# A change to a kernel

A Trainium2 kernel in raw Bass. Each change is traced through the code before it is run; then its result is given, and at the end why.

## The inputs

From the reference program:

~~~python
kernel_name = 'mk_prb_d1_jaxref_r4_65ac6d'
_drawn_inputs = setup_inputs
def setup_inputs(seed: int=0):
    np.random.seed(seed)
    _w = jnp.asarray
    def _L0_attn_setup():
        import jax, jax.numpy as jnp
        import numpy as np
        HEADS = 8
        DIM_HEAD = 64
        SCALE = DIM_HEAD ** (-0.5)
        key = jax.random.key(seed)
        k1, k2, k3 = jax.random.split(key, 3)
        B, N, D = (2, 512, 256)
        dim_inner = HEADS * DIM_HEAD
        x = jax.random.normal(k1, (B, N, D), dtype=jnp.float32)
        W_qkv = jax.random.normal(k2, (6 * dim_inner, D), dtype=jnp.float32) * 0.02
        W_out = jax.random.normal(k3, (D, dim_inner), dtype=jnp.float32) * 0.02
        return {'x': x, 'W_qkv': W_qkv, 'W_out': W_out}
    _L0_attn_in = _L0_attn_setup()
    def _L0_ffn_setup():
        import jax, jax.numpy as jnp
        import numpy as np
        DIM = 256
        HIDDEN = 768
        SCALE = 1.0 / 127.0
        def _dequant(w_int, dtype):
            return w_int.astype(dtype) * jnp.asarray(SCALE, dtype)
        key = jax.random.key(seed)
        k_x, k_g, k_u, k_d = jax.random.split(key, 4)
        x = jax.random.normal(k_x, (4, 512, DIM), dtype=jnp.float32)
        w_gate = jax.random.randint(k_g, (HIDDEN, DIM), -127, 128, dtype=jnp.int32)
        w_up = jax.random.randint(k_u, (HIDDEN, DIM), -127, 128, dtype=jnp.int32)
        w_down = jax.random.randint(k_d, (DIM, HIDDEN), -127, 128, dtype=jnp.int32)
        return {'x': x, 'w_gate': w_gate, 'w_up': w_up, 'w_down': w_down}
    _L0_ffn_in = _L0_ffn_setup()
    _d = {'L0_attn_x': _L0_attn_in['x'], 'L0_attn_W_qkv': _L0_attn_in['W_qkv'], 'L0_attn_W_out': _L0_attn_in['W_out'], 'L0_ffn_w_gate': _L0_ffn_in['w_gate'], 'L0_ffn_w_up': _L0_ffn_in['w_up'], 'L0_ffn_w_down': _L0_ffn_in['w_down']}
    _x0 = _d['L0_attn_x']
    _d['L0_attn_x'] = jax.random.normal(jax.random.fold_in(jax.random.key(seed), 1), (8, 512, 256), dtype=_x0.dtype)
    del _x0
    return _d
def setup_inputs(seed=0):
    import zlib
    import numpy as np
    out = dict(_drawn_inputs(seed))
    spreads = {}
    factors = {'L0_attn_W_qkv': 58.509, 'L0_attn_W_out': 57.19}
    for name, (base, spread) in spreads.items():
        noise = np.random.default_rng([zlib.crc32(name.encode()), seed]).standard_normal(out[name].shape)
        drawn = base * np.exp(spread * noise) if base else spread * noise
        out[name] = jnp.asarray(drawn.astype(out[name].dtype))
    for name, factor in factors.items():
        out[name] = (out[name] * factor).astype(out[name].dtype)
    return out
~~~

## The kernel

This version passes the check below. Parts that the changes do not touch are left out, as marked.

~~~python
import numpy as np
import concourse.bass as bass
from concourse import mybir
from contextlib import ExitStack
F32 = mybir.dt.float32
F32R = mybir.dt.float32r
I32 = mybir.dt.int32
ALU = mybir.AluOpType
ACT = mybir.ActivationFunctionType
P = 128
BATCH, SEQ, DIM = 8, 512, 256
HEADS, DH = 8, 64
INNER = HEADS * DH
HIDDEN = 768
KD = DIM // P
TT = SEQ // P
HT = HIDDEN // P
OT = INNER // P
PAIRS = HEADS // 2
EPS = 1e-5
QU, KU, VU, QC, KC, VC = range(6)
W_ORDER = (QU, KU, VU, VC, QC, KC)
TRI = 1280
# ... lines 24 to 26 left out
HIGH, LOW = 0, 1
# ... lines 28 to 35 left out
class Shared:
    def __init__(self, nc, ctx):
        def sb(name, shape, dt):
            return ctx.enter_context(nc.sbuf_tensor(name, shape, dt))
        self.ident = sb("ident", [P, P], F32)
        self.minus_half = sb("minus_half", [P, TT], F32)
        self.xb = sb("xb", [P, TT, DIM], F32)
# ... lines 43 to 51 left out
        size = 2 * KD * HIDDEN
        self.gate_w = words[:, 0:size].rearrange("p (a k h) -> p a k h", a=2, k=KD)
        self.up_w = words[:, size:2 * size].rearrange("p (a k h) -> p a k h", a=2, k=KD)
        self.down_w = words[:, 2 * size:3 * size].rearrange("p (a m d) -> p a m d", a=2, m=HT)
        self.out_w = words[:, 3 * size:3 * size + 2 * OT * DIM].rearrange("p (a m d) -> p a m d", a=2, m=OT)
class LayerNorm:
    def __init__(self, nc, ctx, tag, sh, first, ticks):
        self.sh, self.first, self.ticks = sh, first, ticks
        self.loaded, self.stats_done, self.agg_done, self.var_done, self.rstd_done, self.done = (
            ctx.enter_context(nc.semaphore(f"{tag}_{name}"))
# ... lines 62 to 66 left out
        sh, nth = self.sh, b - self.first + 1
# ... lines 68 to 84 left out
        sh = self.sh
# ... lines 86 to 91 left out
def prologue(nc, x, W_qkv, sh):
    ctx = ExitStack()
    with ctx:
        def sem(name):
            return ctx.enter_context(nc.semaphore(name))
        raw = ctx.enter_context(nc.sbuf_tensor("w_raw", [P, KD, 6 * INNER], F32))
# ... lines 98 to 105 left out
        norm = LayerNorm(nc, ctx, "w", sh, 0, ticks)
# ... lines 107 to 123 left out
        def _(pe):
            pe.wait_ge(ident_ready, 1)
            pe.wait_ge(norm.done, 1)
# ... lines 127 to 132 left out
        def _(act):
            for n, t in enumerate(W_ORDER):
                if n == 2:
                    for c in range(KD):
                        act.wait_ge(x_turned, c + 1)
                        act.activation(sh.xT[:, HIGH, c, :], x_banks[c][:, :], ACT.Copy).then_inc(x_high_done, 1)
                cols = slice(t * INNER, (t + 1) * INNER)
                act.wait_ge(loaded[t], 16)
                act.activation(sh.W[:, HIGH, :, cols], raw[:, :, cols], ACT.Copy,
                               scale=KC_FACTOR if t == KC else 1.0).then_inc(high_done, 1)
        @block.vector
        def _(dve):
            norm.take_stats(dve, 0)
            norm.scale(dve, 0)
            for n, t in enumerate(W_ORDER):
# ... lines 148 to 153 left out
                dve.wait_ge(high_done, n + 1)
                dve.scalar_tensor_tensor(sh.W[:, LOW, :, cols], raw[:, :, cols], KC_FACTOR if t == KC else 1.0,
                                         sh.W[:, HIGH, :, cols].bitcast(F32), ALU.mult, ALU.subtract)
FIRST, MIDDLE, LAST = range(3)
BANKS = 8
STEPS = PAIRS
# ... lines 160 to 169 stand in the diff
    g = step - LAG.get(kind, 0)
    if kind in ("proj", "V"):
        return step < LAST_G
    if kind == "XT":
        return step % STEPS == 2
    return 0 <= g <= LAST_G and (step <= LAST_G or kind in ("O", "Sc", "PT"))
def bank_history():
    held, before = {}, {}
# ... lines 178 to 190 left out
def attention(nc, x, w_gate, w_up, w_down, W_out, sh, heads_out):
    ctx = ExitStack()
    with ctx:
        def sb(name, shape, dt):
            return ctx.enter_context(nc.sbuf_tensor(name, shape, dt))
        def sem(name):
            return ctx.enter_context(nc.semaphore(name))
        ident, xb, xT = sh.ident, sh.xb, sh.xT
        qu_s = sb("qu_s", [P, 2, SEQ], F32R)
        ku_s = sb("ku_s", [P, 2, SEQ], F32R)
        vu_s = sb("vu_s", [P, 2, SEQ], F32R)
        qc_s = sb("qc_s", [P, 2, 2, SEQ], F32R)
        kc_s = sb("kc_s", [P, 2, 2, SEQ], F32R)
        v_s = sb("v_s", [P, 2, TT, 4, 2, DH], F32R)
        L_s = sb("L_s", [P, 2, 2, TRI], F32R)
# ... lines 206 to 212 stand in the diff
        inv = sb("inv", [P, 2, 4], F32)
# ... lines 214 to 227 stand in the diff
        o_filled = sem("o_filled")
        proj_filled = sem("proj_filled")
        v_filled = sem("v_filled")
        scores_filled = sem("scores_filled")
        xT_filled = sem("xT_filled")
        Su_filled = sem("Su_filled")
        PT_filled = sem("PT_filled")
        xT_high = sem("xT_high")
        xT_low = sem("xT_low")
        proj_high = sem("proj_high")
        proj_low = sem("proj_low")
        v_high = sem("v_high")
        v_low = sem("v_low")
# ... lines 241 to 243 left out
        L_ready = sem("L_ready")
# ... lines 245 to 253 left out
        prob_ready = sem("prob_ready")
# ... lines 255 to 259 left out
        w_loaded = [sem(f"w_loaded{i}") for i in range(4)]
        made_float = sem("made_float")
        low_max_taken = sem("low_max_taken")
        low_max_gathered = sem("low_max_gathered")
        largest_taken = sem("largest_taken")
        w_high = sem("w_high")
        w_low = sem("w_low")
        ticks = sem("ticks")
        ln = LayerNorm(nc, ctx, "a", sh, 1, ticks)
        def bank(kind, n):
            banks = BANKS_OF[kind, n]
            both = double[banks[0] // 2]
            return both if len(banks) == 2 else both[:, banks[0] % 2, :]
        def wait_before(eng, signal, value):
            eng.wait_ge(signal, value)
            eng.sem_inc(ticks, 1)
        def proj_count(g, t):
            return g * 5 + PROJ_ORDER.index(t) + 1
        def after(g, j):
            return g * 3 + j + 1
# ... lines 280 to 308 left out
        def _(sp):
            def load_weight(n, tile, src):
                sp.dma_start(tile.rearrange("p (n d) -> p n d", d=src.shape[1]), src.rearrange("(n p) d -> p n d", p=P)) \
                  .then_inc(w_loaded[n], 16)
            def store_o(g, par):
                sp.wait_ge(o_copied, 2 * g + 2)
                sp.sem_inc(ticks, 1)
                sp.dma_start(heads_out[bass.ds(g * P, P), :], o_s[:, par, :]).then_inc(o_stored[par], 16)
            def step(part, b, q, g, back1, back2, ahead):
                if q == 0:
                    if part != FIRST:
# ... lines 320 to 339 stand in the diff
        @block.gpsimd
        def _(pool):
            def mask_silu(g, j):
                wait_before(pool, silu_done, after(g, j))
                first, n = [(WIDE[4] + 384, 1), (WIDE[3] + 256, 2), (WIDE[2] + 128, 1)][j]
                v = gate[:, :, first:first + n * P].rearrange("p h (n c) -> p h n c", n=n)
                pool.affine_select(out=v, in_=v, compare_op=ALU.is_ge, fill=MASKED, base=0,
                                   pattern=[[0, 2], [0, n], [-1, P]], channel_multiplier=1).then_inc(silu_masked, 1)
            def mask_tanh(g, j):
                wait_before(pool, tanh_done, after(g, j))
# ... lines 350 to 353 left out
            def mask_T(g, j):
                wait_before(pool, T_low, after(g, j))
# ... lines 356 to 360 left out
            def norm(g, j):
                wait_before(pool, inv_done, after(g, j))
                for h in range(2):
                    for w in ROWS[j]:
                        v = prob[:, h, WIDE[w]:WIDE[w] + w * P]
                        last = pool.tensor_scalar(v, v, inv[:, h, w - 1:w], None, ALU.mult)
                last.then_inc(prob_ready, 1)
            def step(part, b, q, g, back1, back2, ahead):
# ... lines 369 to 388 stand in the diff
                at = g if isinstance(g, int) else STEPS + g_in(g, b)
                for old, m, back in BEFORE[kind, n, at]:
                    if not (old == "V" and kind == "V"):
                        pe.wait_ge(*emptied(old, m, g - back, b if old != "XT" else b - turns_back(at, back)))
                return bank(kind, n)
# ... lines 394 to 405 left out
            def project_into(out, t, p):
                cols = slice(t * INNER + p * P, t * INNER + (p + 1) * P)
                n = 0
                for k in range(KD):
                    for a, c in PRODUCTS:
                        last = pe.matmul(out, sh.W[:, a, k, cols], xT[:, c, k, :], start=(n == 0), stop=(n == 3 * KD - 1))
                        n += 1
                last.then_inc(proj_filled, 1)
            def project(part, b, q, g, t):
                project_into(take_bank(part, b, g, "proj", t)[:, :], t, (q + 1) % PAIRS)
            def values_into(out, half, two):
# ... lines 417 to 426 left out
            def look_ahead(part, b, g, j):
                if j == 0:
                    pe.wait_ge(proj_low, proj_count(g, KU))
# ... lines 430 to 438 left out
            def term1(part, b, q, g, j):
                if j == 0:
                    pe.wait_ge(proj_low, proj_count(g, QC))
# ... lines 442 to 450 left out
            def scores(part, b, q, g, j):
                if j == 0:
                    pe.wait_ge(proj_low, proj_count(g - 1, KC))
                par = (q - 1) % 2
# ... lines 455 to 463 left out
            def sum_up(part, b, g, j):
                if j == 0:
                    pe.wait_ge(T_ready, after(g, 2))
                    pe.wait_ge(L_ready, after(g, 2))
# ... lines 468 to 476 left out
                                                 start=(J == I and n == 0), stop=(J == 0 and n == 2))
                last.then_inc(Su_filled, 1)
            def turn_row(out, h, w):
                K = TT - w
                for I in range(K, TT):
# ... lines 482 to 499 stand in the diff
                    slot = (2 * (q - 2) + h) % HEADS
                    pe.wait_ge(PT_low, after(g - 2, 1 + h))
                    for K in range(TT):
                        at = WIDE[TT - K]
                        for c in (HIGH, LOW):
                            last = pe.matmul(both[:, h, K * P:SEQ], v_s[:, slot // 4, K, slot % 4, :, :],
                                             PT_s[:, h, c, at:at + (TT - K) * P],
                                             start=(K == 0 and c == HIGH), stop=(K == TT - 1 and c == LOW))
# ... lines 508 to 553 stand in the diff
            def high_xT(part, b):
                for k in range(KD):
                    act.wait_ge(xT_filled, b * KD + k + 1)
                    act.activation(xT[:, HIGH, k, :], bank("XT", 0)[:, k, :], ACT.Copy).then_inc(xT_high, 1)
            def high_proj(g, t, par):
                dst = {KU: ku_s[:, HIGH, :], VU: vu_s[:, HIGH, :], KC: kc_s[:, par, HIGH, :],
                       QU: qu_s[:, HIGH, :], QC: qc_s[:, par, HIGH, :]}[t]
                act.wait_ge(proj_filled, proj_count(g, t))
                act.activation(dst, bank("proj", t)[:, :], ACT.Copy).then_inc(proj_high, 1)
            def high_values(n, half, two):
                act.wait_ge(v_filled, n)
                act.activation(v_s[:, half, 2 * two:2 * two + 2, :, HIGH, :],
                               bank("V", 0).rearrange("p (n h c) -> p n h c", n=2, h=4), ACT.Copy).then_inc(v_high, 1)
# ... lines 567 to 574 stand in the diff
                c, n = GROUP[j]
                act.wait_ge(T_filled, after(g, j))
                if j == 0 and not (isinstance(g, int) and g == 0):
                    act.wait_ge(Su_filled, after(g - 1, 2))
                act.activation(T_s[:, :, HIGH, c:c + n], bank("T", j)[:, :, 0:n], ACT.Copy).then_inc(T_high, 1)
            def high_L(g, j):
                c, n = GROUP[j]
                act.wait_ge(tanh_masked, after(g, j))
                act.activation(L_s[:, :, HIGH, c:c + n], tanh_l[:, :, c:c + n], ACT.Copy, bias=1.0).then_inc(L_high, 1)
            def gate_of(g, j):
                c, n = GROUP[j]
                if not (isinstance(g, int) and g == 0):
                    act.wait_ge(scores_emptied, after(g - 1, j))
                act.wait_ge(Su_filled, after(g, j))
                act.activation(gate[:, :, c:c + n], bank("Su", j)[:, :, 0:n], ACT.Tanh, scale=SU_SCALE) \
                   .then_inc(gate_done, 1)
            def exp_of(g, j):
                act.wait_ge(scores_emptied, after(g, j))
                for h in range(2):
                    for w in ROWS[j]:
                        v = prob[:, h, WIDE[w]:WIDE[w] + w * P]
                        last = act.activation(v, v, ACT.Exp, bias=least[:, h, w - 1:w], scale=-1.0,
                                              accum_out=total[:, h, w - 1:w])
                last.then_inc(exp_done, 1)
            def high_PT(g, n):
                act.wait_ge(PT_filled, after(g, n))
                if n == 1:
                    src = bank("PT", 1).rearrange("p (h c) -> p h c", h=2)
                    act.activation(PT_s[:, :, HIGH, 1024:TRI], src, ACT.Copy).then_inc(PT_high, 1)
                else:
                    src = bank("PT", n)[:, :, :].rearrange("p n c -> p (n c)")
                    act.activation(PT_s[:, n // 2, HIGH, 0:1024], src, ACT.Copy).then_inc(PT_high, 1)
            def copy_o_low(g):
                act.wait_ge(o_filled, 2 * g + 2)
                if not (isinstance(g, int) and g == 0):
# ... lines 610 to 652 stand in the diff
            for t in PROJ_ORDER:
                high_proj(0, t, 0)
# ... lines 655 to 669 stand in the diff
            def low_xT(b):
                for k in range(KD):
                    dve.wait_ge(xT_high, b * KD + k + 1)
                    dve.tensor_tensor(xT[:, LOW, k, :], bank("XT", 0)[:, k, :], xT[:, HIGH, k, :].bitcast(F32),
                                      ALU.subtract).then_inc(xT_low, 1)
            def low_proj(g, t, par):
                tile = {KU: ku_s[:, :, :], VU: vu_s[:, :, :], KC: kc_s[:, par, :, :], QU: qu_s[:, :, :],
                        QC: qc_s[:, par, :, :]}[t]
                dve.wait_ge(proj_high, proj_count(g, t))
                dve.tensor_tensor(tile[:, LOW, :], bank("proj", t)[:, :], tile[:, HIGH, :].bitcast(F32),
                                  ALU.subtract).then_inc(proj_low, 1)
            def low_values(n, half, two):
                dve.wait_ge(v_high, n)
                dve.tensor_tensor(v_s[:, half, 2 * two:2 * two + 2, :, LOW, :],
                                  bank("V", 0).rearrange("p (n h c) -> p n h c", n=2, h=4),
                                  v_s[:, half, 2 * two:2 * two + 2, :, HIGH, :].bitcast(F32), ALU.subtract) \
# ... lines 686 to 704 stand in the diff
                c, n = GROUP[j]
                dve.wait_ge(L_high, after(g, j))
                dve.scalar_tensor_tensor(L_s[:, :, LOW, c:c + n], tanh_l[:, :, c:c + n], 1.0,
                                         L_s[:, :, HIGH, c:c + n].bitcast(F32), ALU.add, ALU.subtract) \
                   .then_inc(L_ready, 1)
            def low_T(g, j):
                c, n = GROUP[j]
                dve.wait_ge(T_high, after(g, j))
                dve.tensor_tensor(T_s[:, :, LOW, c:c + n], bank("T", j)[:, :, 0:n],
                                  T_s[:, :, HIGH, c:c + n].bitcast(F32), ALU.subtract).then_inc(T_low, 1)
            def silu_of(g, j):
                c, n = GROUP[j]
                dve.wait_ge(gate_done, after(g, j))
                dve.scalar_tensor_tensor(gate[:, :, c:c + n], gate[:, :, c:c + n], 1.0, bank("Su", j)[:, :, 0:n],
                                         ALU.add, ALU.mult).then_inc(silu_done, 1)
# ... lines 720 to 727 stand in the diff
                        last = dve.tensor_tensor_reduce(prob[:, h, WIDE[w]:WIDE[w] + w * P],
                                                        bank("Sc", j)[:, h, at:at + w * P],
                                                        gate[:, h, WIDE[w]:WIDE[w] + w * P], SU_SCALE, NO_SCORE,
                                                        ALU.add, ALU.min, least[:, h, w - 1:w])
                last.then_inc(scores_emptied, 1)
            def inverse(g, j):
                for h in range(2):
                    for i, w in enumerate(ROWS[j]):
                        if h == 0 and i == 0:
                            dve.wait_ge(exp_done, after(g, j))
                        last = dve.reciprocal(inv[:, h, w - 1:w], total[:, h, w - 1:w])
                last.then_inc(inv_done, 1)
            def low_PT(g, n):
                dve.wait_ge(PT_high, after(g, n))
# ... lines 742 to 748 left out
            def sum_o(g, par):
                if not (isinstance(g, int) and g < 2):
                    dve.wait_ge(o_stored[par], (g // 2) * 16 if isinstance(g, int) else stored_before(g))
# ... lines 752 to 754 left out
                    dve.tensor_tensor(o_s[rows, par, :], bank("O", 0)[0:DH, h, :], o_low[:, h, :], ALU.add) \
# ... lines 756 to 759 left out
            def norm(g, j):
                wait_before(dve, inv_done, after(g, j))
                for h in range(2):
                    for w in ROWS[j]:
                        v = prob[:, h, WIDE[w]:WIDE[w] + w * P]
                        last = dve.tensor_scalar(v, v, inv[:, h, w - 1:w], None, ALU.mult)
                last.then_inc(prob_ready, 1)
# ... lines 767 to 827 stand in the diff
            inverse(LAST_G, 0)
            norm(LAST_G, 0)
            minus_scores(LAST_G, 2)
            inverse(LAST_G, 1)
# ... lines 832 to 843 stand in the diff
    with ctx:
        def sb(name, shape, dt):
            return ctx.enter_context(nc.sbuf_tensor(name, shape, dt))
        def sem(name):
            return ctx.enter_context(nc.semaphore(name))
        xb, xT = sh.xb, sh.xT
# ... lines 850 to 855 left out
        def pb(name):
            return ctx.enter_context(nc.psum_tensor(name, [P, 512], F32))
# ... lines 858 to 860 left out
        XT = [pb(f"f_XT{i}") for i in range(2)]
# ... lines 862 to 865 left out
        xT_low = sem("f_xT_low")
# ... lines 867 to 879 left out
        norm = LayerNorm(nc, ctx, "f", sh, 1, ticks)
# ... lines 881 to 887 left out
        def _(sp):
            def rows(t, b, n):
                return t[bass.ds(b * n, n), :]
            def store_y(b):
                sp.wait_ge(y_done, 2 * b + 2)
                sp.sem_inc(ticks, 1)
                sp.dma_start(rows(out, b, SEQ).rearrange("(n p) d -> p n d", p=P), y_s[:, :, :]).then_inc(y_stored, 16)
            def load_o(b):
                sp.dma_start(o_in[:, :, :], rows(heads_out, b, INNER).rearrange("(n p) d -> p n d", p=P)).then_inc(o_loaded, 16)
            def program(b, part):
                if part == FIRST:
                    load_o(0)
                if part != LAST:
                    if part != FIRST:
                        sp.wait_ge(xT_low, b * KD)
# ... lines 903 to 1107 left out
        sh = Shared(nc, ctx)
# ... lines 1109 to 1126 left out
~~~

## The check

Each version is built for the chip and then run in the instruction-level simulator with its race detector on. The run must end, and the outputs must be finite and agree with the reference within bounds. A version can fail by a data race, a semaphore race, a deadlock, NaN or inf, wrong values, a read of memory that it has not written, or a refusal by the build. The simulator fills memory that was never written with NaN and refuses most reads of bytes that still belong to an earlier tile. The race detector takes semaphore waits and drains, with what follows from them, as order. Queue order serves between TensorE's matmuls and transposes, except in the row-tile case below; on another engine it does not order a compute instruction's write after an earlier compute instruction's read, whatever the distance. It also counts as data races, when nothing orders them, two engines on one PSUM bank and 32-partition quadrant, reads included; two matmuls from different row tiles of one tiling mode into one bank and quadrant; and two Pool instructions in which different Q7 cores both read or both write the same 16 partitions, the cores being counted from each operand's start partition. A wait on an engine's compute instruction covers its earlier compute instructions. Most reads of SBUF or PSUM bytes last written under another tensor's name are refused, padding included.

## Change 1, to the kernel above

~~~diff
--- before.py
+++ after.py
@@ -160,10 +160,10 @@
 LAST_G = BATCH * PAIRS - 1
 PROJ_ORDER = [QU, KU, VU, QC, KC]
 TURNS = [("L", 0, (0, 1)), ("L", 1, (2, 3)), ("L", 2, (4, 5)), ("T", 0, (6, 7)), ("T", 1, (0, 1)), ("T", 2, (2, 3)),
-         ("proj", QU, (4,)), ("proj", KU, (5,)), ("O", 0, (6, 7)), ("proj", VU, (0,)), ("V", 0, (1,)),
-         ("Sc", 0, (2, 3)), ("Sc", 1, (4, 5)), ("Sc", 2, (6, 7)), ("proj", QC, (0,)), ("proj", KC, (1,)),
-         ("XT", 0, (2, 3)), ("Su", 0, (4, 5)), ("Su", 1, (6, 7)), ("PT", 0, (0, 1)), ("PT", 1, (2,)),
-         ("PT", 2, (4, 5)), ("Su", 2, (6, 7))]
+         ("O", 0, (4, 5)), ("proj", QU, (6,)), ("proj", KU, (7,)), ("Sc", 0, (0, 1)), ("Sc", 1, (2, 3)),
+         ("Sc", 2, (4, 5)), ("proj", VU, (6,)), ("V", 0, (7,)), ("proj", QC, (0,)), ("proj", KC, (1,)),
+         ("XT", 0, (2, 3)), ("Su", 0, (4, 5)), ("Su", 1, (6, 7)), ("Su", 2, (0, 1)), ("PT", 0, (2, 3)),
+         ("PT", 1, (4,)), ("PT", 2, (6, 7))]
 BANKS_OF = {(kind, n): banks for kind, n, banks in TURNS}
 LAG = {"O": 2, "Sc": 1, "PT": 1, "proj": -1, "V": 0, "XT": 0}
 def there(kind, step):
@@ -206,7 +206,7 @@
         T_s = sb("T_s", [P, 2, 2, TRI], F32R)
         gate = sb("gate", [P, 2, TRI], F32)
         prob = sb("prob", [P, 2, TRI], F32)
-        tanh_l = prob
+        tanh_l = sb("tanh_l", [P, 2, TRI], F32)
         PT_s = sb("PT_s", [P, 2, 2, TRI], F32R)
         least = sb("least", [P, 2, 4], F32)
         total = sb("total", [P, 2, 4], F32)
@@ -214,14 +214,14 @@
         o_low = sb("o_low", [DH, 2, SEQ], F32)
         o_s = sb("o_s", [P, 2, SEQ], F32)
         size = KD * HIDDEN
-        int_gate = sb("int_gate", [P, size], I32)
-        int_up = sb("int_up", [P, size], I32)
-        raw_out = xb[:, :, :].rearrange("p n c -> p (n c)")
+        raw = tanh_l[:, :, :].rearrange("p h c -> p (h c)")
+        raw_int = raw[:, 0:size]
+        raw_out = raw[:, size:size + OT * DIM]
         low_max = sb("low_max", [P, 3], F32)
-        low_row = sb("low_row", [1, 3 * P], F32)
+        low_row = gate[0:1, 0, 0:3 * P]
         largest = sb("largest", [1, 1], F32)
-        natural = [int_gate[:, :].bitcast(F32), int_up[:, :].bitcast(F32), int_gate[:, :].bitcast(F32), raw_out]
-        placed = [v[:, :, :, :].rearrange("p a k c -> p a (k c)") for v in (sh.gate_w, sh.up_w, sh.down_w, sh.out_w)]
+        natural = [raw_int, raw_out, raw_int, raw_int]
+        placed = [v[:, :, :, :].rearrange("p a k c -> p a (k c)") for v in (sh.gate_w, sh.out_w, sh.up_w, sh.down_w)]
         double = [ctx.enter_context(nc.psum_tensor(f"X{i}", [P, 2, 512], F32)) for i in range(BANKS // 2)]
         L_filled = sem("L_filled")
         T_filled = sem("T_filled")
@@ -320,20 +320,20 @@
                         sp.wait_ge(xT_low, b * KD)
                         sp.sem_inc(ticks, 1)
                     ln.load(sp, x, 0 if part == LAST else b + 1)
-                    if part == LAST:
-                        load_weight(0, int_gate[:, :], w_gate)
-                        load_weight(1, int_up[:, :], w_up)
                 if part == LAST and q == 3:
-                    sp.wait_ge(xT_low, BATCH * KD)
-                    load_weight(3, raw_out, W_out)
+                    sp.wait_ge(L_ready, after(LAST_G, 2))
+                    load_weight(0, raw_int.bitcast(I32), w_gate)
+                    load_weight(1, raw_out, W_out)
                     sp.wait_ge(w_low, 1)
-                    load_weight(2, int_gate[:, :], w_down)
+                    load_weight(2, raw_int.bitcast(I32), w_up)
                 if back2:
                     store_o(g - 2, q % 2)
             batches(sp, lambda b, part: run_steps(b, part, step))
+            store_o(LAST_G - 1, 0)
+            sp.wait_ge(w_low, 3)
+            load_weight(3, raw_int.bitcast(I32), w_down)
             sp.wait_ge(low_max_taken, 3)
-            sp.dma_start(low_row[:, :], low_max[:, :]).then_inc(low_max_gathered, 16)
-            store_o(LAST_G - 1, 0)
+            sp.dma_start(low_row, low_max[:, :]).then_inc(low_max_gathered, 16)
             store_o(LAST_G, 1)
             sp.wait_ge(o_stored[0], 16 * BATCH * PAIRS // 2)
             sp.wait_ge(o_stored[1], 16 * BATCH * PAIRS // 2)
@@ -369,20 +369,19 @@
                 mask_tanh(g, 0)
                 mask_tanh(g, 1)
                 mask_tanh(g, 2)
-                if back1:
-                    mask_silu(g - 1, 2)
                 mask_T(g, 0)
                 mask_T(g, 1)
                 mask_T(g, 2)
                 if q == 1:
                     ln.take_rstd(pool, b + 1)
                 if back1:
-                    for j in range(3):
-                        norm(g - 1, j)
+                    norm(g - 1, 0)
+                    norm(g - 1, 1)
+                    norm(g - 1, 2)
                 mask_silu(g, 0)
                 mask_silu(g, 1)
+                mask_silu(g, 2)
             batches(pool, lambda b, part: run_steps(b, part, step))
-            mask_silu(LAST_G, 2)
         @block.tensor
         def _(pe):
             def take_bank(part, b, g, kind, n):
@@ -482,18 +481,18 @@
                     last = pe.transpose(out[:, (I - K) * P:(I - K + 1) * P],
                                         prob[:, h, WIDE[I + 1] + K * P:WIDE[I + 1] + (K + 1) * P], ident[:, :])
                 return last
-            def turn_probs(part, b, g):
-                pe.wait_ge(prob_ready, after(g - 1, 2))
-                for n, h in ((0, 0), (1, None), (2, 1)):
-                    tile = take_bank(part, b, g, "PT", n)
-                    if n == 1:
-                        turn_row(tile[:, 0:256], 0, 2)
-                        last = turn_row(tile[:, 256:512], 1, 2)
-                    else:
-                        turn_row(tile[:, 0, 0:512], h, 4)
-                        turn_row(tile[:, 1, 0:384], h, 3)
-                        last = turn_row(tile[:, 1, 384:512], h, 1)
-                    last.then_inc(PT_filled, 1)
+            def turn_probs(part, b, g, n):
+                if n == 0:
+                    pe.wait_ge(prob_ready, after(g - 1, 2))
+                tile = take_bank(part, b, g, "PT", n)
+                if n == 1:
+                    turn_row(tile[:, 0:256], 0, 2)
+                    last = turn_row(tile[:, 256:512], 1, 2)
+                else:
+                    turn_row(tile[:, 0, 0:512], n // 2, 4)
+                    turn_row(tile[:, 1, 0:384], n // 2, 3)
+                    last = turn_row(tile[:, 1, 384:512], n // 2, 1)
+                last.then_inc(PT_filled, 1)
             def attend(part, b, q, g):
                 both = take_bank(part, b, g, "O", 0)
                 for h in range(2):
@@ -508,46 +507,53 @@
                     last.then_inc(o_filled, 1)
             def step(part, b, q, g, back1, back2, ahead):
                 now["q"] = q
-                for j in range(3):
-                    look_ahead(part, b, g, j)
-                for j in range(3):
-                    term1(part, b, q, g, j)
+                look_ahead(part, b, g, 0)
+                look_ahead(part, b, g, 1)
+                look_ahead(part, b, g, 2)
+                term1(part, b, q, g, 0)
+                term1(part, b, q, g, 1)
+                term1(part, b, q, g, 2)
+                if back2:
+                    attend(part, b, q, g)
                 if ahead:
                     if q == 3:
                         pe.wait_ge(xT_low, (b + 1) * KD)
                     project(part, b, q, g, QU)
                     project(part, b, q, g, KU)
-                if back2:
-                    attend(part, b, q, g)
+                if back1:
+                    scores(part, b, q, g, 0)
+                    scores(part, b, q, g, 1)
+                    scores(part, b, q, g, 2)
                 if ahead:
                     project(part, b, q, g, VU)
                     values_into(take_bank(part, b, g, "V", 0), (q + 1) // 2 % 2, (q + 1) % 2)
-                if back1:
-                    for j in range(3):
-                        scores(part, b, q, g, j)
-                if ahead:
                     project(part, b, q, g, QC)
                     project(part, b, q, g, KC)
                 if q == 2:
                     transpose_x(part, b, g)
                 sum_up(part, b, g, 0)
                 sum_up(part, b, g, 1)
+                sum_up(part, b, g, 2)
                 if back1:
-                    turn_probs(part, b, g)
-                sum_up(part, b, g, 2)
-            for t in PROJ_ORDER:
-                if t == QC:
-                    pe.wait_ge(proj_low, proj_count(0, VU))
-                if t == KC:
-                    pe.wait_ge(v_low, 1)
-                project_into(bank("proj", t)[:, :], t, 0)
-                if t == VU:
-                    values_into(bank("V", 0), 0, 0)
+                    turn_probs(part, b, g, 0)
+                    turn_probs(part, b, g, 1)
+                    turn_probs(part, b, g, 2)
+            project_into(bank("proj", QU)[:, :], QU, 0)
+            project_into(bank("proj", KU)[:, :], KU, 0)
+            pe.wait_ge(proj_low, proj_count(0, QU))
+            project_into(bank("proj", VU)[:, :], VU, 0)
+            pe.wait_ge(proj_low, proj_count(0, KU))
+            values_into(bank("V", 0), 0, 0)
+            project_into(bank("proj", QC)[:, :], QC, 0)
+            project_into(bank("proj", KC)[:, :], KC, 0)
             batches(pe, lambda b, part: run_steps(b, part, step))
             attend(LAST, BATCH, 0, LAST_G + 1)
-            for j in range(3):
-                scores(LAST, BATCH, 0, LAST_G + 1, j)
-            turn_probs(LAST, BATCH, LAST_G + 1)
+            scores(LAST, BATCH, 0, LAST_G + 1, 0)
+            scores(LAST, BATCH, 0, LAST_G + 1, 1)
+            scores(LAST, BATCH, 0, LAST_G + 1, 2)
+            turn_probs(LAST, BATCH, LAST_G + 1, 0)
+            turn_probs(LAST, BATCH, LAST_G + 1, 1)
+            turn_probs(LAST, BATCH, LAST_G + 1, 2)
             attend(LAST, BATCH, 1, LAST_G + 2)
         @block.scalar
         def _(act):
@@ -567,8 +573,8 @@
             def tanh_of_L(g, j):
                 c, n = GROUP[j]
                 act.wait_ge(L_filled, after(g, j))
-                if j == 0 and not (isinstance(g, int) and g < 2):
-                    act.wait_ge(PT_filled, after(g - 2, 2))
+                if not (isinstance(g, int) and g == 0):
+                    act.wait_ge(L_ready, after(g - 1, j))
                 act.activation(tanh_l[:, :, c:c + n], bank("L", j)[:, :, 0:n], ACT.Tanh, scale=LOOK_SCALE) \
                    .then_inc(tanh_done, 1)
             def high_T(g, j):
@@ -610,43 +616,49 @@
                     act.wait_ge(o_copied, 2 * g)
                 act.activation(o_low[:, :, :], bank("O", 0)[DH:P, :, :], ACT.Copy).then_inc(o_low_copied, 1)
             def high_weights(n):
-                act.wait_ge(made_float, n + 1)
+                if n == 1:
+                    act.wait_ge(w_loaded[1], 16)
+                else:
+                    act.wait_ge(made_float, (1, 0, 2, 3)[n])
                 act.activation(placed[n][:, HIGH, :], natural[n], ACT.Copy).then_inc(w_high, 1)
             def step(part, b, q, g, back1, back2, ahead):
                 par = (q + 1) % 2
-                for j in range(3):
-                    tanh_of_L(g, j)
-                if back1:
-                    gate_of(g - 1, 2)
-                for j in range(3):
-                    high_T(g, j)
-                for j in range(3):
-                    high_L(g, j)
+                tanh_of_L(g, 0)
+                tanh_of_L(g, 1)
+                tanh_of_L(g, 2)
+                high_T(g, 0)
+                high_T(g, 1)
+                high_T(g, 2)
+                high_L(g, 0)
+                high_L(g, 1)
+                high_L(g, 2)
+                if back2:
+                    copy_o_low(g - 2)
                 if ahead:
                     high_proj(g + 1, QU, par)
                     high_proj(g + 1, KU, par)
-                if back2:
-                    copy_o_low(g - 2)
+                if back1:
+                    exp_of(g - 1, 0)
                 if ahead:
                     high_proj(g + 1, VU, par)
                     high_values(g + 2, (q + 1) // 2 % 2, (q + 1) % 2)
                 if back1:
-                    exp_of(g - 1, 0)
+                    exp_of(g - 1, 1)
                 if ahead:
                     high_proj(g + 1, QC, par)
                 if back1:
-                    exp_of(g - 1, 1)
+                    exp_of(g - 1, 2)
                 if ahead:
                     high_proj(g + 1, KC, par)
                 if q == 2:
                     high_xT(part, b)
-                if back1:
-                    exp_of(g - 1, 2)
                 gate_of(g, 0)
                 gate_of(g, 1)
+                gate_of(g, 2)
                 if back1:
-                    for n in range(3):
-                        high_PT(g - 1, n)
+                    high_PT(g - 1, 0)
+                    high_PT(g - 1, 1)
+                    high_PT(g - 1, 2)
                 if part == LAST and q == 3:
                     high_weights(0)
                     high_weights(1)
@@ -655,15 +667,13 @@
                 if t == VU:
                     high_values(1, 0, 0)
             batches(act, lambda b, part: run_steps(b, part, step))
-            gate_of(LAST_G, 2)
             copy_o_low(LAST_G - 1)
             for j in range(3):
                 exp_of(LAST_G, j)
             high_weights(2)
             for n in range(3):
                 high_PT(LAST_G, n)
-            act.wait_ge(w_loaded[3], 16)
-            act.activation(placed[3][:, HIGH, :], natural[3], ACT.Copy).then_inc(w_high, 1)
+            high_weights(3)
             copy_o_low(LAST_G)
         @block.vector
         def _(dve):
@@ -686,19 +696,18 @@
                    .then_inc(v_low, 1)
             def make_float(n):
                 dve.wait_ge(w_loaded[n], 16)
-                ints = (int_gate, int_up, int_gate)[n]
-                dve.tensor_copy(natural[n], ints[:, :]).then_inc(made_float, 1)
+                dve.tensor_copy(natural[n], natural[n].bitcast(I32)).then_inc(made_float, 1)
             def low_weights(n):
                 dve.wait_ge(w_high, n + 1)
                 dve.tensor_tensor(placed[n][:, LOW, :], natural[n], placed[n][:, HIGH, :].bitcast(F32),
                                   ALU.subtract).then_inc(w_low, 1)
             def take_low_max(n):
                 dve.wait_ge(w_low, n + 1)
-                dve.tensor_reduce(low_max[:, n:n + 1], placed[n][:, LOW, :].bitcast(F32), mybir.AxisListType.X, ALU.max,
-                                  apply_absolute_value=True).then_inc(low_max_taken, 1)
+                dve.tensor_reduce(low_max[:, max(n - 1, 0):max(n, 1)], placed[n][:, LOW, :].bitcast(F32),
+                                  mybir.AxisListType.X, ALU.max, apply_absolute_value=True).then_inc(low_max_taken, 1)
             def take_has_low():
                 dve.wait_ge(low_max_gathered, 16)
-                dve.tensor_reduce(largest[:, :], low_row[:, :], mybir.AxisListType.X, ALU.max).then_inc(largest_taken, 1)
+                dve.tensor_reduce(largest[:, :], low_row, mybir.AxisListType.X, ALU.max).then_inc(largest_taken, 1)
                 dve.wait_ge(largest_taken, 1)
                 dve.tensor_scalar(sh.has_low[:, :], largest[:, :], 0.0, None, ALU.is_gt)
             def low_L(g, j):
@@ -720,8 +729,8 @@
             def minus_scores(g, j):
                 wait_before(dve, scores_filled, after(g, j))
                 wait_before(dve, silu_masked, after(g, j))
-                if j == 0:
-                    wait_before(dve, L_ready, after(g + 1, 2)) if not (isinstance(g, int) and g == LAST_G) else None
+                if j == 0 and not (isinstance(g, int) and g == 0):
+                    wait_before(dve, PT_filled, after(g - 1, 2))
                 for h in range(2):
                     for w in ROWS[j]:
                         at = WIDE[w] - GROUP[j][0]
@@ -767,61 +776,57 @@
             def step(part, b, q, g, back1, back2, ahead):
                 par = (q + 1) % 2
                 now["stored"] = (b * 2 + (q - 2 - (q % 2)) // 2) * 16
-                if back1:
-                    silu_of(g - 1, 2)
-                for j in range(3):
-                    low_T(g, j)
-                for j in range(3):
-                    low_L(g, j)
+                low_T(g, 0)
+                low_T(g, 1)
+                low_T(g, 2)
+                low_L(g, 0)
+                low_L(g, 1)
+                low_L(g, 2)
+                if back2:
+                    sum_o(g - 2, q % 2)
                 if ahead:
                     low_proj(g + 1, QU, par)
                     low_proj(g + 1, KU, par)
-                if back2:
-                    sum_o(g - 2, q % 2)
-                if ahead:
-                    low_proj(g + 1, VU, par)
-                    low_values(g + 2, (q + 1) // 2 % 2, (q + 1) % 2)
                 if back1:
                     minus_scores(g - 1, 0)
                     minus_scores(g - 1, 1)
                     inverse(g - 1, 0)
                     minus_scores(g - 1, 2)
                 if ahead:
+                    low_proj(g + 1, VU, par)
+                    low_values(g + 2, (q + 1) // 2 % 2, (q + 1) % 2)
+                if back1:
+                    inverse(g - 1, 1)
+                if ahead:
                     low_proj(g + 1, QC, par)
                 if back1:
-                    inverse(g - 1, 1)
+                    inverse(g - 1, 2)
                 if ahead:
                     low_proj(g + 1, KC, par)
                 if q == 2:
                     low_xT(b)
-                if back1:
-                    inverse(g - 1, 2)
                 if q == 0:
                     ln.take_stats(dve, b + 1)
                 if q == 1:
                     ln.scale(dve, b + 1)
                 silu_of(g, 0)
                 silu_of(g, 1)
-                if part == LAST and q == 3:
-                    low_weights(0)
+                silu_of(g, 2)
                 if back1:
-                    for n in range(3):
-                        low_PT(g - 1, n)
+                    low_PT(g - 1, 0)
+                    low_PT(g - 1, 1)
+                    low_PT(g - 1, 2)
                 if part == LAST:
-                    if q == 2:
+                    if q == 3:
                         make_float(0)
-                        make_float(1)
-                    if q == 3:
+                        low_weights(0)
                         low_weights(1)
                         take_low_max(0)
-                        take_low_max(1)
             for t in PROJ_ORDER:
                 low_proj(0, t, 0)
                 if t == VU:
                     low_values(1, 0, 0)
             batches(dve, lambda b, part: run_steps(b, part, step))
-            silu_of(LAST_G, 2)
-            make_float(2)
             sum_o(LAST_G - 1, 0)
             minus_scores(LAST_G, 0)
             minus_scores(LAST_G, 1)
@@ -832,12 +837,15 @@
             norm(LAST_G, 1)
             inverse(LAST_G, 2)
             norm(LAST_G, 2)
+            make_float(2)
             low_weights(2)
             for n in range(3):
                 low_PT(LAST_G, n)
             take_low_max(2)
+            make_float(3)
             low_weights(3)
             sum_o(LAST_G, 1)
+            take_low_max(3)
             take_has_low()
 def ffn_and_sum(nc, x, sh, heads_out, out):
     ctx = ExitStack()
~~~

### Trace

**Step 1. The diff in order.**
- TURNS: new bank order; `O` (4,5), `QU` 6, `KU` 7, `Sc` 0-5, `VU` 6, `V` 7, `Su` 2 on (0,1), `PT` on (2,3), (4), (6,7).
- `tanh_l` is its own tensor; `int_gate`, `int_up` and `low_row` go. `raw` views `tanh_l`, `low_row` views `gate`. Weight order becomes gate, out, up, down.
- SP: the weight loads move behind `L_ready`, `w_low` 1 and `w_low` 3.
- Pool: `mask_silu(g, 2)` moves into step g.
- PE: `attend` earlier, `VU`/`V` after scores, `sum_up` 2 before `turn_probs`; new prologue waits.
- ACT: `tanh_of_L` waits `L_ready`; weight waits and step order change.
- DVE: in-place `make_float`, `low_max` columns, a `PT_filled` wait in `minus_scores`, new order and tail.

**Step 2. Shapes and space.** `tanh_l` adds 10240 B per partition; two 6144 B tiles and 1536 B go, so use falls by 3584 B. `raw` holds 2560 words; `raw_int` is 0:1536 and `raw_out` 1536:2560, an exact fit. `placed[1]` is out_w, 4 × 256 = 1024 columns, equal to `raw_out`; the others are 1536. `max(n - 1, 0):max(n, 1)` gives 0:1, 1:2, 2:3 for n = 0, 2, 3. All three columns are written before the gather.

**Step 3. Does TURNS match PE issue?** PE issues L×3, T×3, O, QU, KU, Sc×3, VU, V, QC, KC, XT, Su×3, PT×3. TURNS has that order. After step 31 the tail issues O, Sc×3, PT×3, O, which also agrees. The bodies of `bank_history` and `emptied` are left out; `take_bank` waits on each entry of `BEFORE`.

**Step 4. Prologue banks.** QU goes to 6, KU to 7. VU reuses 6 after `proj_low` ≥ 1, which is QU. V reuses 7 after `proj_low` ≥ 2, which is KU. QC and KC take fresh banks 0 and 1. ACT and DVE go QU, KU, VU, V, QC, KC, so nothing waits backwards. At step 0, T0 needs banks 6 and 7. Would a missing V history entry hurt? `term1` waits `proj_low` ≥ 4, and DVE performs `low_values(1,...)` before its fourth `low_proj`; that wait covers V as well.

**Step 5. A middle step g, looked at as a possible cycle.** L0 needs Su2(g-1), L1 needs PT0, L2 needs PT1 and Su0, T0 needs PT2: all emptied by the end of DVE step g-1. T1, T2 and O follow `tanh_of_L`. `tanh_of_L(g, j)` waits `L_ready` after(g-1, j), signalled one step earlier. QU and KU follow `low_T(g, 0)`; Sc0 and Sc1 follow `low_T` 1 and 2; Sc2 follows O, emptied by `sum_o`, which DVE runs before `low_proj`. DVE minus 0 and 1, `inverse(g - 1, 0)`, minus 2 need exp 0 only, and ACT places exp 0 before VU. VU needs QU emptied, V needs KU. Exp 1, QC, exp 2, KC on ACT pair with inverse 1, QC, inverse 2, KC on DVE. Su0 follows Sc2, Su1 follows VU and V, Su2 follows QC and KC. Pool norms g-1 before `mask_silu(g, ...)`, and norm needs only the inverses, which stand before silu on DVE. PT1 waits Su0 and PT2 waits Su1. The graph has no back edge.

**Step 6. `prob`, `least`, `inv`, `total`.** The old aliasing wait is gone. DVE minus 0 for g waits `PT_filled` after(g-1, 2). That count follows `prob_ready`, hence Pool's norm reads of `inv`, hence `inv_done`, `exp_done` and ACT's reads of `least`. So `prob`, `least` and `inv` are free to be rewritten. `total` is rewritten by exp after `scores_emptied` for g, a DVE increment behind the older reciprocals. For g = 0 there is no earlier user. Step 32 uses 30 × 3 + 3 = 93, already reached in step 31.

**Step 7. `tanh_l` and `gate`.** Within a step the chain is tanh, mask, `high_L`, `low_L`, `L_ready`. The new wait per j orders the next write behind both readers, ACT's own included. `gate_of(g, 2)` waits `scores_emptied` after(g-1, 2), which DVE gives earlier in step g.

**Step 8. `T_s`, `L_s`, `v_s`, `vu_s`, `PT_s`.** `high_T(g, 0)` waits `Su_filled` after(g-1, 2), still the last Su; `high_L` follows on ACT, and the DVE low halves follow the highs. V is issued after `attend`, so `v_filled` covers its reads. VU is issued after term1 and scores. PT of g-1 is issued after `attend` of g-2, so `PT_s` is safe too.

**Step 9. Weights, step 31.** SP waits `L_ready` 31 × 3 + 3 = 96, the last use of `tanh_l`, then loads gate and out. DVE `make_float(0)` makes 1; ACT `high_weights(0)` waits 1, `high_weights(1)` waits `w_loaded[1]`; the low halves follow `w_high` 1 and 2. `w_low` 1 lets SP overwrite `raw_int` with up, behind both readers; `raw_out` is disjoint. `store_o(29)` stands behind this wait, but `low_weights(0)` needs no store of 29. Could the destination of the weights overlap projection weights? The line defining `words` is left out; even so, ACT writes after gate_of(31), behind the last projections of step 30.

**Step 10. Tail.** SP stores 30, which needs `sum_o(LAST_G - 1, 0)`, early on DVE. DVE `make_float(2)` gives 2, `high_weights(2)` waits 2, `low_weights(2)` gives `w_low` 3. SP then loads down; `make_float(3)` gives 3, `high_weights(3)` waits 3, `low_weights(3)` waits `w_high` 4. `sum_o(LAST_G, 1)` wants 15 × 16 = 240, the stores of 1 to 29, all issued. `take_low_max(3)` makes `low_max_taken` 3, and SP gathers. PE's transposes wait for the DVE norms, ahead of `make_float(2)`, so ACT's `high_PT` does not stall.

**Step 11. The in-place conversion and `low_row`.** `dve.tensor_copy(natural[n], natural[n].bitcast(I32))` has identical source and destination. The Trainium skill (VectorE: DVE Perf Modes) warns of partial overlap in 2×_2P; here each port rewrites the word it read, so halves do not collide. The gather writes `gate` partition 0 after a DVE increment that follows every minus read; Pool and ACT writes precede those through `silu_masked`. `low_row` is read under the name `gate`, which the DMA wrote.

**Step 12. Weighing.** No printed line leaves an access unordered or a wait unmet. The riskiest new access is the load of `w_gate` and `W_out` over `tanh_l`, closed by `sp.wait_ge(L_ready, after(LAST_G, 2))`. The residual doubt is the unseen bank history under the new TURNS. The forecast is a pass.

Verdict before the run: it passes the check (chance of passing: 87 in 100).

### Result

The version passed the check. It also gave the right result on a Trainium2 chip.

## Why change 1 passed

A near version failed with a data race:

~~~text
PsumBankConflict: PSUM bank conflict (core 0): Activation READ(X3) and the earlier PE WRITE(X3) both use PSUM bank 6, partitions 0-31, and nothing orders them: the earlier instruction is PE instruction #26 and engine Activation is only synchronized with PE instructions through #14.
Prior Instruction I-992 :  PE Matmult out=[dt.float32@X3_set:[[1024, 128], [1, 512]]] in=[dt.float32r@xT_set+512:[[2048, 128], [1, 512]], dt.float32r@W_set+10240:[[12288, 128], [1, 128]]] start_tensor_calc=False stop_tensor_calc=True tile_size=(128, 128) tile_position=(0, 0)  update:S[proj_filled]++1
[cut]
~~~

From that version to this one (the hunks that bear on the fault; 12 others are left out):

~~~diff
--- before.py
+++ after.py
@@ -539,12 +539,12 @@
                     turn_probs(part, b, g, 1)
                     turn_probs(part, b, g, 2)
-            for t in PROJ_ORDER:
-                if t == QC:
-                    pe.wait_ge(proj_low, proj_count(0, VU))
-                if t == KC:
-                    pe.wait_ge(v_low, 1)
-                project_into(bank("proj", t)[:, :], t, 0)
-                if t == VU:
-                    values_into(bank("V", 0), 0, 0)
+            project_into(bank("proj", QU)[:, :], QU, 0)
+            project_into(bank("proj", KU)[:, :], KU, 0)
+            pe.wait_ge(proj_low, proj_count(0, QU))
+            project_into(bank("proj", VU)[:, :], VU, 0)
+            pe.wait_ge(proj_low, proj_count(0, KU))
+            values_into(bank("V", 0), 0, 0)
+            project_into(bank("proj", QC)[:, :], QC, 0)
+            project_into(bank("proj", KC)[:, :], KC, 0)
             batches(pe, lambda b, part: run_steps(b, part, step))
             attend(LAST, BATCH, 0, LAST_G + 1)
~~~

The tightest place is the PE prologue. `TURNS` puts `QU` and `VU` both in bank 6, and `KU` and `V` both in bank 7. The prologue does not call `take_bank`, so only its hand-written waits protect the reuse.

`pe.wait_ge(proj_low, proj_count(0, QU))`, value 1, holds `VU` until DVE has subtracted from the `QU` bank. That DVE work itself follows ACT's copy through `proj_high`. The wait for `proj_count(0, KU)`, value 2, does the same for `V`.

The near version kept the old loop, whose first wait stood before `QC`. Its message names PE instruction #26 writing X3, bank 6. The operand offset 10240 is 6144 + 3072 + 1024, which is the LOW half, k = 1, `VU`. ACT's read of that bank was synchronized only through #14. The read is likely the `QU` copy, as the message does not print it.

In the original kernel the old loop was safe because its table gave `QU`, `KU`, `VU` and `V` banks 4, 5, 0 and 1. Only `QC` and `KC` reused banks there, 0 and 1, and they had waits.

The deciding rule is in the check and the PSUM skill page: two engines on one bank and quadrant need an order. The page says that the hardware does not stall but raises an error.

The trace in hindsight. The forecast was right. Step 4 decided it: it walked banks 6 and 7 through the prologue and closed both reuses with `proj_low` 1 and 2. Steps 3 and 5 rested on the left-out bodies of `bank_history` and `emptied`, and step 8 on left-out readers of `vu_s`. Step 9 left the line defining `words` unseen. The pass settles those doubts for the checker, and the chip run gave the right result. Step 12 named the weight load over `tanh_l` as the riskiest access, while the near version broke at the prologue banks.

To carry over. When a table of PSUM banks is reordered, recheck each code path that takes banks without the generic wait, such as a hand-written prologue, and find before every reuse a wait or a drain, or what follows from them, that orders it after the last reader.
